# A change to a kernel

A Trainium2 kernel in Tile. Each change is traced through the code before it is run; then its result is given, and at the end why.

## The inputs

From the reference program:

~~~python
kernel_name = 'mk_decoder_postln_d1_seqx_r2_1d0daa'
~~~

The reference program's inputs, by name, type and shape:

~~~text
x: float32 [8, 224, 512]
ctx_768: float32 [8, 750, 384]
L0_attn_norm_w: float32 [512]
L0_attn_Wq: float32 [512, 1024]
L0_attn_Wkv: float32 [512, 2048]
L0_attn_Wo: float32 [1024, 512]
L0_attn_q_gamma: float32 [16, 64]
L0_attn_k_gamma: float32 [16, 64]
L0_xattn_Wq: float32 [512, 1024]
L0_xattn_Wk: float32 [384, 1024]
L0_xattn_Wv: float32 [384, 1024]
L0_xattn_Wo: float32 [1024, 512]
L0_xattn_bo: float32 [512]
L0_ffn_w_gate: float32 [2048, 512]
L0_ffn_w_up: float32 [2048, 512]
L0_ffn_w_down: float32 [512, 2048]
~~~

## The kernel

This version passes the check below. Parts that the changes do not touch are left out, as marked.

~~~python
from contextlib import ExitStack
import concourse.bass as bass
import concourse.tile as tile
from concourse import mybir
from concourse._compat import with_exitstack
from concourse.masks import make_identity
F32 = mybir.dt.float32
BF16 = mybir.dt.bfloat16
AF = mybir.ActivationFunctionType
ALU = mybir.AluOpType
AX = mybir.AxisListType
PSUM = bass.MemoryType.PSUM
ENGINES = {
    mybir.EngineType.PE,
    mybir.EngineType.DVE,
    mybir.EngineType.Activation,
    mybir.EngineType.Pool,
}
B, S, DIM = 8, 224, 512
SC, CD = 750, 384
HEADS, DH = 16, 64
INNER = HEADS * DH
HID = 2048
P = 128
Q32 = 32
KEYS = ((0, P), (P, S - P))
NT = len(KEYS)
NX = B * S // P
KD = DIM // P
KC = CD // P
NPAIR = HEADS // 2
CT = 125
NCT = SC // CT
HALF = SC // 2
QH = 4
NCHUNK = 4
CHUNK = DIM * HID // P // NCHUNK
PIECE = 1024
SOFTCLAMP = 50.0
SCALE = DH**-0.5
RMS_EPS = 1.1920928955078125e-07
LN_EPS = 1e-5
CLIP = 1e-5
ROUND = 12582912.0
@with_exitstack
def decoder_block(ctx: ExitStack, tc: tile.TileContext, a: dict, out: bass.AP):
    nc = tc.nc
    const = ctx.enter_context(tc.tile_pool(name="const", bufs=1))
    resid = ctx.enter_context(tc.tile_pool(name="resid", bufs=1))
    wpool = ctx.enter_context(tc.tile_pool(name="weights", bufs=4))
    stat = ctx.enter_context(tc.tile_pool(name="stat", bufs=4))
    x = [resid.tile([P, DIM], F32, name=f"x{i}") for i in range(NX)]
    x_in = a["x"].rearrange("b s d -> (b s) d")
    x_out = out.rearrange("b s d -> (b s) d")
    def load_x(i):
        nc.sync.dma_start(out=x[i], in_=x_in[i * P : (i + 1) * P, :])
    def load_w(name, k, n, part=0):
        w = wpool.tile([P, k, n], F32, tag="w", name=name)
        src = a[name][:, part * n : (part + 1) * n].rearrange("(k p) n -> p k n", p=P)
        for c in range(0, n, 512):
            nc.sync.dma_start(out=w[:, :, c : c + 512], in_=src[:, :, c : c + 512])
        return w
    ws = [wpool.tile([P, KD, INNER], F32, tag="w", name=n) for n in ("wq", "wk", "wv")]
    def load_cols(j, c0, c1):
        name, at = (("attn_Wq", 0), ("attn_Wkv", 0), ("attn_Wkv", INNER))[j]
        src = a[name].rearrange("(k p) n -> p k n", p=P)
        nc.sync.dma_start(out=ws[j][:, :, c0:c1], in_=src[:, :, at + c0 : at + c1])
    norm_w = const.tile([P, KD, 1], F32, name="norm_w")
    nc.sync.dma_start(out=norm_w[:, :, 0], in_=a["norm_w"])
    load_x(0)
    load_cols(0, 0, P)
# ... lines 72 to 74 left out
    gam = const.tile([P, 2, NPAIR, 1], F32, name="gam")
    nc.sync.dma_start(out=gam[:, 0, :, 0], in_=a["q_gamma"])
    nc.sync.dma_start(out=gam[:, 1, :, 0], in_=a["k_gamma"])
    load_cols(2, 0, 512)
    for cols in ((P, 2 * P), (2 * P, INNER)):
        for j in range(2):
            load_cols(j, *cols)
    for i in range(4, NX // 2):
        load_x(i)
    load_cols(2, 512, INNER)
    wq, wk, wv = ws
    for i in range(NX // 2, NX):
        load_x(i)
    wo = load_w("attn_Wo", INNER // P, DIM)
    ident = const.tile([P, P], F32, name="ident")
    make_identity(nc, ident)
    ident16 = const.tile([P, P], BF16, name="ident16")
    nc.vector.tensor_copy(ident16, ident)
    mhalf = const.tile([P, 1], F32, name="mhalf")
    nc.gpsimd.memset(mhalf, -0.5)
    ones = const.tile([P, P], F32, name="ones")
    nc.gpsimd.memset(ones, 1.0)
    gscale = const.tile([P, 2, NPAIR, 1], F32, name="gscale")
    def rsqrt(y, v):
        nc.gpsimd.tensor_tensor(
            y, v, mhalf.to_broadcast([P, v.shape[-1]]), ALU.pow
        )
    def statistics(y, mv, ve):
        st = stat.tile([P, 6], F32, name="ln_st")
        nc.vector.bn_stats(st, y)
        nc.vector.bn_aggr(mv, st)
        nc.vector.tensor_scalar(ve, mv[:, 1:2], LN_EPS, None, ALU.add)
    def layernorm(tiles):
        n = len(tiles)
        mv = stat.tile([P, n, 2], F32, tag=f"ln_mv{n}", name="ln_mv")
        ve = stat.tile([P, n, 1], F32, tag=f"ln_ve{n}", name="ln_ve")
        rs = stat.tile([P, n, 1], F32, tag=f"ln_rs{n}", name="ln_rs")
        for j, i in enumerate(tiles):
            statistics(x[i], mv[:, j, :], ve[:, j, :])
        rsqrt(rs[:, :, 0], ve[:, :, 0])
        def scale():
            for j, i in enumerate(tiles):
                nc.vector.tensor_scalar(
                    x[i], x[i], mv[:, j, 0:1], rs[:, j, :], ALU.subtract, ALU.mult
                )
        return scale
    def pieces(i):
        at = i * P
        while at < (i + 1) * P:
            b = at // S
            n = min((i + 1) * P, (b + 1) * S) - at
            yield b, at - b * S, at - i * P, n
            at += n
# ... lines 128 to 130 left out
    completes = [range(S * b // P, S * (b + 1) // P) for b in range(B)]
    def key_pieces(i):
        for b, c, at, n in pieces(i):
            while n:
                kt = c // P
                row = c % P
                m = min([n, P - row] + [64 if s == 64 else 32 for s in (row, at) if s])
                yield b, kt, row, at, m
                c, at, n = c + m, at + m, n - m
    def project_out(ps, oT, w, i, name, pairs=(0, NPAIR), mm=None):
        if pairs[0] == 0:
            mm = ps.tile([P, DIM], F32, tag="mm", name=name)
# ... lines 143 to 155 left out
    G = 2 * S
    NG = B // 2
    NS = NG * NPAIR
    NB = S // Q32
    TAIL = G % P
# ... lines 161 to 163 left out
    with tc.tile_pool(name="a_sb", bufs=2) as sb, tc.tile_pool(
        name="a_mm", bufs=3, space=PSUM
    ) as ps_mm, tc.tile_pool(name="a_sc", bufs=2, space=PSUM) as ps_sc, tc.tile_pool(
        name="a_ov", bufs=1, space=PSUM
    ) as ps_ov, tc.manual_schedule(engines=ENGINES):
        xnT = sb.tile([P, KD, 2 * G], F32, name="xnT", bufs=1)
        rms = stat.tile([P, NX], F32, name="rms", bufs=1)
        rms_rs = stat.tile([P, NX], F32, name="rms_rs", bufs=1)
        trs, mms = {}, {}
        xn, qk, sq_qk, inv, v, oT, rcs = {}, {}, {}, {}, {}, {}, {}
        prs = [sb.tile([P, 2, NT, S], F32, name=f"pr{i}", bufs=1) for i in range(2)]
        for pr in prs:
            nc.gpsimd.memset(pr[KEYS[1][1] :, :, 1], 0.0)
        def square(i):
            sq = sb.tile([P, DIM], F32, name="sq_x", bufs=1)
            nc.scalar.activation(sq, x[i], AF.Square, accum_out=rms[:, i : i + 1])
        def rms_norms(i0, i1):
            r = rms[:, i0:i1]
            nc.vector.tensor_scalar(r, r, 1.0 / DIM, RMS_EPS, ALU.mult, ALU.add)
            rsqrt(rms_rs[:, i0:i1], r)
        def scale_x(i, eng=None):
            xn[i] = sb.tile([P, DIM], F32, name="xn")
            rs = rms_rs[:, i : i + 1]
            if eng is None:
                nc.scalar.activation(xn[i], x[i], AF.Identity, scale=rs)
            else:
                eng.tensor_scalar(xn[i], x[i], rs, None, ALU.mult)
        def transpose_xn(i):
            y = xn.pop(i)
            trs[i] = tr = ps_mm.tile([P, KD, P], F32, tag="mm", name="tr_x")
            for k in range(KD):
                nc.tensor.transpose(tr[:, k, :], y[:, k * P : (k + 1) * P], ident)
        def copy_xn(i):
            c = i * P % (2 * G)
            nc.vector.tensor_tensor(
                xnT[:, :, c : c + P], trs.pop(i), norm_w.to_broadcast([P, KD, P]),
                ALU.mult,
            )
        def project_qk(m):
            for w in range(2):
                block_qk(m, w, (0, G))
        def block_qk(m, w, cols):
            g, hp = divmod(m, NPAIR)
            c0, c1 = cols
            if (w, c0) == (0, 0):
                qk[m] = sb.tile([P, 2, G], F32, name="qk", bufs=3)
                sq_qk[m] = sb.tile([P, 2, G], F32, name="sq_qk")
            if c0 == 0:
                mms[w] = ps_mm.tile([P, G], F32, tag="mm", name="mm_qk")
# ... lines 213 to 224 left out
        def head_norms(m):
            quarter = sb.tile([P, 4 * NB], F32, name="nm_q", bufs=1)
# ... lines 227 to 230 left out
            other = sb.tile([P, 4 * NB], F32, name="nm_o", bufs=1)
# ... lines 232 to 238 left out
            inv[m] = sb.tile([P, 2, 2 * NB, 1], F32, name="nm_i")
            rsqrt(inv[m].rearrange("p w b o -> p (w b o)"), quarter)
        def scale_qk(m):
            rb, r = sq_qk.pop(m), inv.pop(m)
            for w in range(2):
                nc.vector.transpose(rb[:, w], r[:, w].to_broadcast([P, 2 * NB, Q32]))
            for w in range(2):
                nc.vector.scalar_tensor_tensor(
                    qk[m][:, w], qk[m][:, w], gscale[:, w, m % NPAIR, :], rb[:, w],
                    ALU.mult, ALU.mult,
                )
        def project_v(i, c):
            mm = ps_mm.tile([P, 512], F32, tag="mm", name="mm_v")
# ... lines 252 to 260 left out
            for b, kt, row, at, n in key_pieces(i):
                if (b, c) not in v:
                    v[b, c] = sb.tile([P, NT, 512], F32, name="v", bufs=6)
                nc.scalar.copy(v[b, c][row : row + n, kt, :], mm[at : at + n, :])
        def self_scores(m):
            qT, kT = qk[m][:, 0], qk[m][:, 1]
            scs = []
            for u in range(2):
                sc = ps_sc.tile([P, 2, 512], F32, name="sc_a")
# ... lines 270 to 291 left out
        def inverse_sums(m):
            quarter = sb.tile([P, 2, 2, NB, NT, P // Q32], F32, name="sm_q", bufs=1)
# ... lines 294 to 305 left out
            tot = sb.tile([Q32, 2, 2, NB], F32, name="sm_t", bufs=1)
# ... lines 307 to 310 left out
            isum = sb.tile([P, 2, 2 * NB, 1], F32, name="sm_i", bufs=1)
# ... lines 312 to 320 left out
            rcs[m] = sb.tile([P, 2, S], F32, name="rc_a", bufs=1)
# ... lines 322 to 328 left out
        def self_values(m):
            g, hp = divmod(m, NPAIR)
            ov = ps_ov.tile([P, 2, 256], F32, name="ov_a")
            for u in range(2):
                vt, pr = v[2 * g + u, hp // 4], prs[u]
                for kt, (_, n) in enumerate(KEYS):
                    for j in range(2):
                        h0, c = j * DH, (2 * hp + j) % 8 * DH
                        nc.tensor.matmul(
                            ov[h0 : h0 + DH, u, :S],
                            lhsT=vt[:n, kt, c : c + DH],
                            rhs=pr[:n, j, kt, :],
                            start=(kt == 0),
                            stop=(kt == NT - 1),
                        )
            oT[m] = sb.tile([P, 2, S], F32, name="oT", bufs=14)
            nc.vector.tensor_tensor(oT[m], ov[:, :, :S], rcs.pop(m), ALU.mult)
            if g % 2 == 0:
                if hp == 0:
                    tails[g] = sb.tile([P, NPAIR, TAIL], F32, name="oT_tail", bufs=1)
                nc.gpsimd.tensor_copy(tails[g][:, hp, :], oT[m][:, 1, S - TAIL :])
        def self_output(g, i, hp0=0, hp1=NPAIR):
            if hp0 == 0:
                outs[i] = ps_mm.tile([P, DIM], F32, tag="mm", name="mm_o")
            mm = outs[i]
            at = i * P - g * G
            for hp in range(hp0, hp1):
                o = oT[g * NPAIR + hp].rearrange("p u q -> p (u q)")
                if at < 0:
                    parts = ((0, tails[g - 1][:, hp, :]), (TAIL, o[:, : P - TAIL]))
                else:
                    parts = ((0, o[:, at : at + P]),)
                for row, lhsT in parts:
                    nc.tensor.matmul(
                        mm[row : row + lhsT.shape[-1], :],
                        lhsT=lhsT,
                        rhs=wo[:, hp, :],
                        start=(hp == 0),
                        stop=(hp == NPAIR - 1),
                    )
            if hp1 < NPAIR:
                return
            nc.vector.tensor_tensor(x[i], mm, x[i], ALU.add)
            due.append(i)
        tails, outs, due, scales = {}, {}, [], []
        for i in range(4):
            square(i)
        rms_norms(0, 1)
# ... lines 377 to 392 left out
        block_qk(0, 1, (0, G))
        nc.vector.tensor_scalar(gscale, gam, 1.0, DH**0.5, ALU.add, ALU.mult)
        head_norms(0)
        project_v(0, 0)
# ... lines 397 to 403 left out
        for m in range(NS):
            g, hp = divmod(m, NPAIR)
            if m > 0:
                self_values(m - 1)
            self_scores(m)
            for i in due:
                scales.append(layernorm([i]))
            due.clear()
            if m + 1 < NS:
                scale_qk(m + 1)
            if m + 2 < NS:
                project_qk(m + 2)
            sums = inverse_sums(m)
            next(sums)
            if m + 2 < NS:
                head_norms(m + 2)
            c = 1 - hp // 4
            tiles = opened[g + hp // 4] if g + hp // 4 < NG else ()
            if hp % 4 < len(tiles):
                project_v(tiles[hp % 4], c)
            for _ in sums:
                pass
            for f in scales:
                f()
            scales.clear()
            ahead = opened[g + 1] if g + 1 < NG else ()
            if 2 <= hp < 2 + len(ahead):
                transpose_xn(ahead[hp - 2])
                copy_xn(ahead[hp - 2])
            if hp in out_at[g]:
                self_output(g - 1, closed[g - 1][out_at[g].index(hp)])
            if hp == 0:
                for i in ahead:
                    square(i)
                if ahead:
                    rms_norms(ahead[0], ahead[-1] + 1)
            if 1 <= hp < 1 + len(ahead):
                scale_x(ahead[hp - 1])
            if m == NS - 3:
                xwk = load_w("xattn_Wk", KC, INNER)
                xwq = load_w("xattn_Wq", KD, INNER)
                xwv = load_w("xattn_Wv", KC, INNER)
        last = closed[NG - 1]
        for i in last[:2]:
            self_output(NG - 1, i, 0, NPAIR - 1)
        self_values(NS - 1)
        for i in last[:2]:
            self_output(NG - 1, i, NPAIR - 1)
        for i in last[2:]:
            self_output(NG - 1, i)
        for i in due:
            layernorm([i])()
    wmean = const.tile([P, 3], F32, name="wmean")
    wscale = const.tile([P, 3], F32, name="wscale")
    parts = const.tile([P, 3, NCHUNK], F32, name="w_parts")
    dram = ctx.enter_context(tc.tile_pool(name="dram", bufs=1, space=bass.MemoryType.DRAM))
    ternary = [dram.tile([P, NCHUNK, CHUNK], BF16, name=f"tern{i}") for i in range(3)]
    wdeq = const.tile([P, 3], F32, name="wdeq")
    rounder = const.tile([P, 1], F32, name="rounder")
    nc.vector.memset(rounder, ROUND)
    unrounder = const.tile([P, 1], F32, name="unrounder")
    nc.vector.memset(unrounder, -ROUND)
    ln_mv = const.tile([P, NX, 2], F32, name="ln_mvs")
    ln_ve = const.tile([P, NX, 1], F32, name="ln_ves")
    ln_rs = const.tile([P, NX, 1], F32, name="ln_rss")
    x_mx = const.tile([P, NX, 1], F32, name="x_mx")
    x_qs = const.tile([P, NX, 1], F32, name="x_qs")
    x_deq = const.tile([P, NX, 2], F32, name="x_deq")
    quant = ctx.enter_context(tc.tile_pool(name="quant", bufs=1, reuse_waits="tile"))
    xqTs = {}
    def roots(i0, i1):
        rsqrt(ln_rs[:, i0:i1, 0], ln_ve[:, i0:i1, 0])
    def normalise_x(i):
        nc.vector.tensor_scalar(
            x[i], x[i], ln_mv[:, i, 0:1], ln_rs[:, i, :], ALU.subtract, ALU.mult
        )
        nc.vector.tensor_reduce(
            x_mx[:, i, :], x[i], AX.X, ALU.max, apply_absolute_value=True
        )
    def row_scale(qs, mx):
        nc.vector.tensor_scalar(mx, mx, CLIP, None, ALU.max)
        nc.vector.reciprocal(qs, mx)
        nc.vector.tensor_scalar(qs, qs, 127.0, None, ALU.mult)
    def row_scales(i0, i1):
        mx = x_mx[:, i0:i1, 0]
        row_scale(x_qs[:, i0:i1, 0], mx)
        for j in range(2):
            nc.vector.tensor_scalar(
                x_deq[:, i0:i1, j], mx, wdeq[:, j : j + 1], None, ALU.mult
            )
    def quantise_x(i):
        r = quant.tile([P, DIM], F32, name="xq_r")
        nc.scalar.activation(r, x[i], AF.Identity, bias=rounder, scale=x_qs[:, i, :])
        q = quant.tile([P, DIM], BF16, name="xq_q")
        nc.scalar.activation(q, r, AF.Identity, bias=unrounder)
        xqTs[i] = quant.tile([P, KD, P], BF16, name="xqT", bufs=3)
        nc.sync.dma_start_transpose(out=xqTs[i], in_=q)
    with tc.tile_pool(name="c_sb", bufs=2, reuse_waits="tile") as sb, tc.tile_pool(
        name="c_mm", bufs=7, space=PSUM, reuse_waits="tile"
    ) as ps_mm, tc.tile_pool(
        name="c_ov", bufs=1, space=PSUM, reuse_waits="tile"
    ) as ps_ov, tc.manual_schedule(engines=ENGINES):
        def load_context(b):
            cT = sb.tile([P, KC, SC], F32, name="cT", bufs=1)
            nc.sync.dma_start(
                out=cT, in_=a["ctxT"][b].rearrange("(k p) s -> p k s", p=P)
            )
            return cT
        cT = load_context(0)
        xwo = load_w("xattn_Wo", INNER // P, DIM)
        bo = sb.tile([P, DIM], F32, name="bo", bufs=1)
        nc.sync.dma_start(out=bo, in_=a["xattn_bo"].partition_broadcast(P))
        stage = sb.tile([P, 2, CHUNK], F32, name="w_stage", bufs=1)
        oT = sb.tile([P, NPAIR, 2 * S], F32, name="coT", bufs=1)
        mx = sb.tile([P, 2, S], F32, name="cmx", bufs=1)
        nc.vector.memset(mx, -3.0e38)
        csm = sb.tile([P, 2, S], F32, name="csm", bufs=1)
        nc.vector.memset(csm, 0.0)
        xT = {}
        def stage_chunk(i, c, s):
            name = ("w_gateT", "w_upT", "w_downT")[i]
            kk = (HID // P if i == 2 else KD) // NCHUNK
            nc.sync.dma_start(
                out=stage[:, s, :].rearrange("p (k n) -> p k n", k=kk),
                in_=a[name].rearrange("(k p) n -> p k n", p=P)[:, c * kk : (c + 1) * kk, :],
            )
        def weight_sum(i, c, s):
            nc.scalar.activation(
                stage[:, s, :], stage[:, s, :], AF.Abs, accum_out=parts[:, i, c : c + 1]
            )
        def weight_means():
            tot = ps_mm.tile([P, 3, NCHUNK], F32, tag="mm", name="w_tot")
            nc.tensor.matmul(
                tot.rearrange("p i c -> p (i c)"),
                lhsT=ones,
                rhs=parts.rearrange("p i c -> p (i c)"),
                start=True,
                stop=True,
            )
            nc.vector.tensor_reduce(wmean, tot, AX.X, ALU.add)
            nc.vector.tensor_scalar(
                wmean, wmean, 1.0 / (DIM * HID), CLIP, ALU.mult, ALU.max
            )
            nc.vector.reciprocal(wscale, wmean)
            nc.vector.tensor_scalar(wdeq, wmean, 1.0 / 127.0, None, ALU.mult)
        def weight_round(i, c, s, h):
            piece = stage[:, s, h * PIECE : (h + 1) * PIECE]
            nc.scalar.activation(
                piece, piece, AF.Identity, bias=rounder, scale=wscale[:, i : i + 1]
            )
            return lambda: nc.vector.tensor_scalar(
                piece, piece, ROUND - 1.0, ROUND + 1.0, ALU.max, ALU.min
            )
        def weight_store(i, c, s, h):
            piece = stage[:, s, h * PIECE : (h + 1) * PIECE]
            w = sb.tile([P, PIECE], BF16, name="w_t", bufs=1)
            nc.scalar.activation(w, piece, AF.Identity, bias=unrounder)
            nc.sync.dma_start(
                out=ternary[i][:, c, h * PIECE : (h + 1) * PIECE], in_=w
            )
        def load_ternary(i, k, n):
            w = wpool.tile([P, k, n], BF16, tag="w", name=f"ternary{i}")
            nc.sync.dma_start(
                out=w.rearrange("p k n -> p (k n)"),
                in_=ternary[i].rearrange("p c n -> p (c n)"),
            )
            return w
        def weight_steps():
            chunks = [(i, c) for i in range(3) for c in range(NCHUNK)]
            stage_chunk(*chunks[0], 0)
            for n, (i, c) in enumerate(chunks):
                yield
                if n + 1 < len(chunks):
                    stage_chunk(*chunks[n + 1], (n + 1) % 2)
                weight_sum(i, c, n % 2)
            yield
            stage_chunk(*chunks[0], 0)
            weight_means()
            before = None
            for n, (i, c) in enumerate(chunks):
                for h in range(CHUNK // PIECE):
                    yield
                    if before:
                        weight_store(*before)
                    if h == 0 and n + 1 < len(chunks):
                        stage_chunk(*chunks[n + 1], (n + 1) % 2)
                    before = (i, c, n % 2, h)
                    late.append(weight_round(*before))
            yield
            weight_store(*before)
        def transpose_x(b):
            for i in needs[b]:
                tr = ps_mm.tile([P, KD, P], F32, tag="mm", name="tr_x1")
                for k in range(KD):
                    nc.tensor.transpose(
                        tr[:, k, :], x[i][:, k * P : (k + 1) * P], ident
                    )
                for pb, c, at, n in pieces(i):
                    if pb not in xT:
                        xT[pb] = sb.tile([P, KD, S], F32, name="xT")
                    nc.scalar.copy(xT[pb][:, :, c : c + n], tr[:, :, at : at + n])
        VN = QH * DH
        def values(cT, g, v, half):
            for c0, n in ((3 * half, 2), (3 * half + 2, 1)):
                mm = ps_mm.tile([CT, 2, VN], F32, tag="mm", name="mm_v")
                for i in range(n):
                    c = c0 + i
                    for k in range(KC):
                        nc.tensor.matmul(
                            mm[:, i, :],
                            lhsT=cT[:, k, c * CT : (c + 1) * CT],
                            rhs=xwv[:, k, g * VN : (g + 1) * VN],
                            start=(k == 0),
                            stop=(k == KC - 1),
                        )
                nc.scalar.copy(v[:, c0 : c0 + n, :], mm[:, 0:n, :])
        def keys(cT, hp, kT, c):
            mm = ps_mm.tile([P, HALF], F32, tag="mm", name="mm_k")
            for k in range(KC):
                nc.tensor.matmul(
                    mm,
                    lhsT=xwk[:, k, hp * P : (hp + 1) * P],
                    rhs=cT[:, k, c * HALF : (c + 1) * HALF],
                    start=(k == 0),
                    stop=(k == KC - 1),
                )
            nc.scalar.copy(kT[:, c * HALF : (c + 1) * HALF], mm)
        def queries(xT, hp):
            qT = sb.tile([P, S], F32, name="cqT")
            mm = ps_mm.tile([P, S], F32, tag="mm", name="mm_q")
            for k in range(KD):
                nc.tensor.matmul(
                    mm,
                    lhsT=xwq[:, k, hp * P : (hp + 1) * P],
                    rhs=xT[:, k, :],
                    start=(k == 0),
                    stop=(k == KD - 1),
                )
            nc.vector.tensor_scalar(qT, mm, SCALE, None, ALU.mult)
            return qT
        def scores(kT, qT):
            pT = sb.tile([CT, 2, NCT, S], F32, name="cpT")
            m2 = sb.tile([CT, 2, 2, S], F32, name="cm2", bufs=1)
            for c2 in range(NCT // 2):
                sc = [
                    ps_mm.tile([CT, 2, S], F32, tag="mm", name=f"sc_c{j}")
                    for j in range(2)
                ]
                for i in range(2):
                    ct = 2 * c2 + i
                    for j in range(2):
                        h0 = j * DH
                        nc.tensor.matmul(
                            sc[j][:, i, :],
                            lhsT=kT[h0 : h0 + DH, ct * CT : (ct + 1) * CT],
                            rhs=qT[h0 : h0 + DH, :],
                            start=True,
                            stop=True,
                        )
                for j in range(2):
                    nc.scalar.copy(pT[:, j, 2 * c2 : 2 * c2 + 2, :], sc[j])
                    if c2 > 0:
                        nc.vector.tensor_tensor(
                            m2[:, j], sc[j], pT[:, j, 0:2, :] if c2 == 1 else m2[:, j],
                            ALU.max,
                        )
            nc.vector.tensor_tensor(
                mx[:CT], m2[:, :, 0, :], m2[:, :, 1, :], ALU.max
            )
            return pT
        def across(first, last):
            kinds = slice(1 if last else 0, 1 if first else 2)
            quarter = sb.tile([P, 2, 2 * NB], F32, name="mx_r", bufs=1)
            for k, y, op in ((0, mx, ALU.max), (1, csm, ALU.add))[kinds]:
                nc.vector.tensor_reduce(
                    quarter[:, k], y.rearrange("p j (b c) -> p (j b) c", c=Q32), AX.X, op,
                    apply_transpose=True,
                )
            side = sb.tile([Q32, 2, 2 * NB, P // Q32], F32, name="mx_s", bufs=1)
            for g in range(P // Q32):
                nc.vector.tensor_copy(
                    side[:, kinds, :, g], quarter[g * Q32 : (g + 1) * Q32, kinds]
                )
            res = sb.tile([P, 4, NB, 1], F32, name="mx_n")
            if not last:
                nc.vector.tensor_reduce(
                    res[:Q32, 1:3, :, 0].rearrange("p j b -> p (j b)"), side[:, 0], AX.X,
                    ALU.max, negate=True,
                )
            if not first:
                tot = sb.tile([Q32, 2, NB], F32, name="mx_t", bufs=1)
                nc.vector.tensor_reduce(
                    tot.rearrange("p j b -> p (j b)"), side[:, 1], AX.X, ALU.add
                )
                nc.vector.reciprocal(res[:Q32, 0:4:3, :, 0], tot)
            for g in range(1, P // Q32):
                lo, hi = (0, 3) if g == 1 else (1, 4)
                if first:
                    lo, hi = 1, 3
                elif last:
                    lo, hi = (0, 1) if g == 1 else (3, 4)
                own = slice(lo, hi)
                nc.vector.tensor_copy(
                    res[g * Q32 : (g + 1) * Q32, own, :, 0], res[:Q32, own, :, 0]
                )
            return res
        def negated_maxima(res):
            nm = ps_mm.tile([P, 2, S], F32, tag="mm", name="mx_b")
            nc.vector.transpose(
                nm.rearrange("p j q -> p (j q)"),
                res[:, 1:3].rearrange("p j b o -> p (j b) o").to_broadcast([P, 2 * NB, Q32]),
            )
            return nm
        def exponentials(pT, nm):
            psum = csm[:CT]
            for j in range(2):
                nc.vector.tensor_tensor(
                    pT[:, j],
                    pT[:, j],
                    nm[:CT, j]
                    .rearrange("p (o q) -> p o q", o=1)
                    .to_broadcast([CT, NCT, S]),
                    ALU.add,
                )
                nc.scalar.activation(pT[:, j], pT[:, j], AF.Exp)
                half = sb.tile([CT, NCT // 2, S], F32, name="csh", bufs=1)
                nc.gpsimd.tensor_tensor(half, pT[:, j, 0:3], pT[:, j, 3:6], ALU.add)
                nc.gpsimd.tensor_tensor(psum[:, j], half[:, 0], half[:, 1], ALU.add)
                nc.gpsimd.tensor_tensor(psum[:, j], psum[:, j], half[:, 2], ALU.add)
        def weighted(hp, pT, v):
            ov = ps_ov.tile([P, S], F32, name="ov_c")
            for ct in range(NCT):
                for j in range(2):
                    h0, hq = j * DH, (2 * hp + j) % QH
                    nc.tensor.matmul(
                        ov[h0 : h0 + DH, :],
                        lhsT=v[:, ct, hq * DH : (hq + 1) * DH],
                        rhs=pT[:, j, ct, :],
                        start=(ct == 0),
                        stop=(ct == NCT - 1),
                    )
            return ov
        def normalise(b, hp, ov, res):
            rc = sb.tile([P, S], F32, name="rc_c", bufs=1)
            for j in range(2):
                half = slice(j * DH, (j + 1) * DH)
                nc.vector.transpose(
                    rc[half], res[half, 3 * j].to_broadcast([DH, NB, Q32])
                )
            c = b % 2 * S
            nc.vector.tensor_tensor(oT[:, hp, c : c + S], ov, rc, ALU.mult)
        def cross_project(i, k0, k1):
            outs[i] = project_out(
                ps_mm, oT, xwo, i, "mm_co", (k0, k1), outs.get(i)
            )
        def cross_add(i):
            nc.gpsimd.tensor_tensor(x[i], x[i], bo, ALU.add)
            nc.vector.tensor_tensor(x[i], outs.pop(i), x[i], ALU.add)
            statistics(x[i], ln_mv[:, i, :], ln_ve[:, i, :])
        def cross_finish(i):
            cross_project(i, 0, NPAIR)
            cross_add(i)
        norm_at = {}
        for n, i0, i1 in ((4 * NPAIR + 2, 0, 7), (7 * NPAIR + 1, 7, NX - 3)):
            norm_at[n] = (roots, i0, i1)
            for i in range(i0, i1):
                norm_at[n + 1 + i - i0] = (normalise_x, i)
            norm_at[n + 1 + i1 - i0] = (row_scales, i0, i1)
        norm_at[6 * NPAIR] = (quantise_x, 0)
        norm_at[6 * NPAIR + 1] = (quantise_x, 1)
        units = [(b, hp) for b in range(B) for hp in range(NPAIR)]
        steps = weight_steps()
        kq, vs, outs = {}, {}, {}
        late = []
        def half_values(n):
            g = (n + 1) // 2
            if g < len(units) // 2:
                if (n + 1) % 2 == 0:
                    vs[g] = sb.tile([CT, NCT, VN], F32, name="cv")
                values(cT, g % (NPAIR // 2), vs[g], (n + 1) % 2)
        END_U = len(units) - 1
        for n in range(-1, len(units)):
            if n >= 0:
                b, hp = units[n]
                pT = scores(*kq.pop(n))
                res = across(n == 0, False)
                nm = negated_maxima(res)
                norm = norm_at.get(n)
                if norm is None or norm[0] is not roots:
                    next(steps, None)
            if n >= 1:
                ov = weighted(units[n - 1][1], got, vs[(n - 1) // 2])
            if n < END_U:
                nb, nhp = units[n + 1]
                if nhp == 0:
                    transpose_x(nb)
                kT = sb.tile([P, SC], F32, name="ckT")
                keys(cT, nhp, kT, 0)
            if n >= 0:
                exponentials(pT, nm)
                got = pT
            if n < END_U:
                keys(cT, nhp, kT, 1)
                kq[n + 1] = (kT, queries(xT[nb], nhp))
            if n >= 1:
                normalise(*units[n - 1], ov, res)
            if n < END_U:
                half_values(n)
                if nhp == NPAIR - 1 and nb + 1 < B:
                    cT = load_context(nb + 1)
            for f in late:
                f()
            late.clear()
            if n >= 0 and norm is not None:
                norm[0](*norm[1:])
            if n >= 1 and units[n - 1][1] == NPAIR - 1:
                for i in completes[units[n - 1][0]]:
                    if i != NX - 3:
                        cross_finish(i)
            if n == END_U - 1:
                wg = load_ternary(0, KD, HID)
                wu = load_ternary(1, KD, HID)
                wd = load_ternary(2, HID // P, DIM)
        cross_finish(NX - 3)
        cross_project(NX - 2, 0, NPAIR - 1)
        ov = weighted(units[END_U][1], got, vs[END_U // 2])
        normalise(*units[END_U], ov, across(False, True))
        cross_project(NX - 1, 0, NPAIR - 1)
        for i in (NX - 2, NX - 1):
            cross_project(i, NPAIR - 1, NPAIR)
            cross_add(i)
    with tc.tile_pool(name="f_sb", bufs=2, reuse_waits="tile") as sb, tc.tile_pool(
        name="f_mm", bufs=6, space=PSUM, reuse_waits="tile"
    ) as ps_mm, tc.tile_pool(
        name="f_dn", bufs=2, space=PSUM, reuse_waits="tile"
    ) as ps_dn, tc.manual_schedule(engines=ENGINES):
        hs, mhs, hqs, dns, deqs = {}, {}, {}, {}, {}
        NC = HID // 512
        END = NX - 1
        def gate_up(i, c):
            if c == 0:
                hs[i] = sb.tile([P, HID], F32, name="h")
                mhs[i] = stat.tile([P, NC], F32, name="mh_c")
            cols = slice(c * 512, (c + 1) * 512)
            acc = []
            for w in (wg, wu):
                mm = ps_mm.tile([P, 512], F32, tag="mm", name="mm_f")
                for k in range(KD):
                    nc.tensor.matmul(
                        mm,
                        lhsT=xqTs[i][:, k, :],
# ... lines 855 to 859 left out
            gate = sb.tile([P, 512], F32, name="gate", bufs=3)
# ... lines 861 to 869 left out
        def scale_h(i):
            mh = stat.tile([P, 1], F32, name="mh")
            nc.vector.tensor_reduce(
                mh, mhs[i] if i == END else hs[i], AX.X, ALU.max,
                apply_absolute_value=True,
            )
            qs = stat.tile([P, 1], F32, name="qs")
            row_scale(qs, mh)
            deq = stat.tile([P, 1], F32, name="deq2", bufs=6)
            nc.vector.tensor_scalar(deq, wdeq[:, 2:3], mh, None, ALU.mult)
            deqs[i] = qs, deq
        HALF_H = HID // 2
        def round_h(i):
            h, (qs, _) = hs[i], deqs[i]
            q = hqs[i] = sb.tile([P, HID], BF16, name="hq_q")
# ... lines 885 to 894 left out
        def quantise_h(i):
            h, q = hs.pop(i), hqs[i]
            nc.vector.tensor_scalar(
                q[:, HALF_H:], h[:, HALF_H:], ROUND, 127.0, ALU.subtract, ALU.min
            )
            hqT = sb.tile([P, HID // P, P], BF16, name="hqT", bufs=4)
            nc.sync.dma_start_transpose(out=hqT, in_=q)
            hqs[i] = hqT
        def quantise_end():
            h, (qs, _) = hs[END], deqs[END]
            q = hqs[END] = sb.tile([P, HID], BF16, name="hq_q")
# ... lines 906 to 915 left out
        def transpose_end():
            q = hqs[END]
            hqs[END] = hqT = sb.tile([P, HID // P, P], BF16, name="hqT", bufs=4)
            for g in range(2):
                tr = ps_mm.tile([P, 8, P], BF16, tag="mm", name="tr_hq")
                for j in range(8):
                    k = 8 * g + j
                    nc.tensor.transpose(tr[:, j, :], q[:, k * P : (k + 1) * P], ident16)
                nc.scalar.copy(hqT[:, 8 * g : 8 * g + 8, :], tr)
        def contract(i):
            hqT = hqs.pop(i)
            dns[i] = ps_dn.tile([P, DIM], F32, name="dn")
            for k in range(HID // P):
                nc.tensor.matmul(
                    dns[i],
                    lhsT=hqT[:, k, :],
                    rhs=wd[:, k, :],
                    start=(k == 0),
                    stop=(k == HID // P - 1),
                )
        groups = ((0, 6), (6, 9), (9, 12), (12, END), (END, NX))
        ready = []
        def add(i):
            _, deq = deqs.pop(i)
            nc.vector.scalar_tensor_tensor(
                x[i], dns.pop(i), deq, x[i], ALU.mult, ALU.add
            )
            statistics(x[i], ln_mv[:, i, :], ln_ve[:, i, :])
            for i0, i1 in groups:
                if i == i1 - 1:
                    roots(i0, i1)
                    ready.extend(range(i0, i1))
        def store(eng, n):
            for i in ready[:n]:
                eng.tensor_scalar(
                    x[i], x[i], ln_mv[:, i, 0:1], ln_rs[:, i, :], ALU.subtract, ALU.mult
                )
                nc.sync.dma_start(out=x_out[i * P : (i + 1) * P, :], in_=x[i])
            del ready[:n]
        LAG = 3
# ... lines 956 to 990 left out
):
# ... lines 992 to 994 left out
    def by_partition(v):
        return np.asarray(v).reshape(-1, P).T
# ... lines 997 to 1016 left out
    aps = {
        n: nc.dram_tensor(n, v.shape, mybir.dt.from_np(v.dtype), kind="ExternalInput").ap()
        for n, v in arrays.items()
    }
    out = nc.dram_tensor("out", (B, S, DIM), F32, kind="ExternalOutput").ap()
# ... lines 1022 to 1026 left out
~~~

## The check

Each version is built for the chip and then run in the instruction-level simulator with its race detector on. The run must end, and the outputs must be finite and agree with the reference within bounds. A version can fail by a data race, a semaphore race, a deadlock, NaN or inf, wrong values, a read of memory that it has not written, or a refusal by the build. The simulator fills memory that was never written with NaN and refuses most reads of bytes that still belong to an earlier tile. Tile gives a tile its slot at its first write; tiles of one tag take their slots in the order in which the code first writes them, while other ready work may be reordered; a deadlock over slots is found when the kernel is built.

## Change 1, to the kernel above

~~~diff
--- before.py
+++ after.py
@@ -1,4 +1,5 @@
 from contextlib import ExitStack
+from functools import partial
 import concourse.bass as bass
 import concourse.tile as tile
 from concourse import mybir
@@ -32,6 +33,7 @@
 CT = 125
 NCT = SC // CT
 HALF = SC // 2
+NSUM = 5
 QH = 4
 NCHUNK = 4
 CHUNK = DIM * HID // P // NCHUNK
@@ -85,7 +87,42 @@
     wq, wk, wv = ws
     for i in range(NX // 2, NX):
         load_x(i)
-    wo = load_w("attn_Wo", INNER // P, DIM)
+    dram = ctx.enter_context(tc.tile_pool(name="dram", bufs=1, space=bass.MemoryType.DRAM))
+    room = wpool.tile([P, KD * INNER], F32, tag="w", name="w_room")
+    sums_w = dram.tile([P, 2, NPAIR // 2, NSUM, P], F32, name="w_sums")
+    def room_load(j):
+        src = a[("xattn_Wk", "xattn_Wv")[j]].rearrange("(k p) n -> p k n", p=P)
+        nc.sync.dma_start(
+            out=room[:, : KC * INNER].rearrange("p (k n) -> p k n", k=KC), in_=src
+        )
+    def room_sums(j):
+        blk = room[:, : KC * INNER].rearrange("p (k g c n) -> p k c g n", k=KC, c=2, n=P)
+        o1, o2 = (
+            room[:, KC * INNER + i * 512 : KC * INNER + (i + 1) * 512].rearrange(
+                "p (g n) -> p g n", n=P
+            )
+            for i in range(2)
+        )
+        b = lambda k, c: blk[:, k, c]
+        sub = lambda y, p, q: nc.gpsimd.tensor_tensor(y, p, q, ALU.subtract)
+        sub(o1, b(0, 1), b(0, 0))
+        yield
+        sub(b(0, 1), b(1, 1), b(0, 1))
+        yield
+        sub(o2, b(1, 1), o1)
+        yield
+        sub(b(1, 0), b(1, 0), o2)
+        yield
+        sub(b(2, 1), b(2, 0), b(2, 1))
+        for i, y in enumerate((o1, o2, b(0, 1), b(1, 0), b(2, 1))):
+            nc.sync.dma_start(out=sums_w[:, j, :, i, :], in_=y)
+        yield
+    room_load(0)
+    room_steps = room_sums(0), room_sums(1)
+    wo = room.rearrange("p (k n) -> p k n", k=INNER // P)
+    def load_wo():
+        src = a["attn_Wo"].rearrange("(k p) n -> p k n", p=P)
+        nc.sync.dma_start(out=wo, in_=src)
     ident = const.tile([P, P], F32, name="ident")
     make_identity(nc, ident)
     ident16 = const.tile([P, P], BF16, name="ident16")
@@ -370,6 +407,36 @@
                 return
             nc.vector.tensor_tensor(x[i], mm, x[i], ALU.add)
             due.append(i)
+        ctx_even = xw = None
+        CTX = KC * SC + 4 * HALF
+        contexts = {}
+        def open_context(b, t):
+            contexts[b] = (
+                t[:, : KC * SC].rearrange("p (k r s) -> p k r s", k=KC, r=2),
+                t[:, KC * SC :].rearrange("p (i s) -> p i s", i=4),
+            )
+        def load_context(b):
+            nc.sync.dma_start(
+                out=contexts[b][0].rearrange("p k r s -> p k (r s)"),
+                in_=a["ctxT"][b].rearrange("(k p) s -> p k s", p=P),
+            )
+        def sum_context(b, i):
+            c, s = contexts[b]
+            y, p, q, op = (
+                (s[:, 0], c[:, 0, 1], c[:, 1, 1], ALU.add),
+                (s[:, 1], s[:, 0], c[:, 0, 0], ALU.subtract),
+                (s[:, 2], c[:, 0, 0], c[:, 0, 1], ALU.subtract),
+                (s[:, 3], c[:, 1, 0], s[:, 1], ALU.subtract),
+            )[i]
+            nc.gpsimd.tensor_tensor(y, p, q, op)
+        def load_blocks(j, g):
+            src = a[("xattn_Wk", "xattn_Wv")[j]].rearrange("(k p) n -> p k n", p=P)
+            c = 2 * g * P
+            nc.sync.dma_start(out=xw[:, j, 0:KC], in_=src[:, :, c : c + P])
+            nc.sync.dma_start(
+                out=xw[:, j, KC : KC + 2], in_=src[:, 1:KC, c + P : c + 2 * P]
+            )
+            nc.sync.dma_start(out=xw[:, j, KC + 2 :], in_=sums_w[:, j, g])
         tails, outs, due, scales = {}, {}, [], []
         for i in range(4):
             square(i)
@@ -439,10 +506,26 @@
                     rms_norms(ahead[0], ahead[-1] + 1)
             if 1 <= hp < 1 + len(ahead):
                 scale_x(ahead[hp - 1])
+            for _ in range({0: 2, 1: 3, 3: 2, 4: 3}.get(m, 0)):
+                next(room_steps[m // 3])
+            if m == 1:
+                room_load(1)
+            if m == 4:
+                load_wo()
             if m == NS - 3:
-                xwk = load_w("xattn_Wk", KC, INNER)
-                xwq = load_w("xattn_Wq", KD, INNER)
-                xwv = load_w("xattn_Wv", KC, INNER)
+                xw = wpool.tile([P, 2, KC + 2 + NSUM, P], F32, tag="w", name="xw")
+                xwq = wpool.tile([P, KD, INNER], F32, tag="w", name="xattn_Wq")
+                ctx_even = wpool.tile([P, CTX], F32, tag="w", name="ctx_even")
+                open_context(0, ctx_even)
+                load_context(0)
+                load_blocks(0, 0)
+                nc.sync.dma_start(
+                    out=xwq, in_=a["xattn_Wq"].rearrange("(k p) n -> p k n", p=P)
+                )
+                load_blocks(1, 0)
+            if m == NS - 1:
+                for i in range(4):
+                    sum_context(0, i)
         last = closed[NG - 1]
         for i in last[:2]:
             self_output(NG - 1, i, 0, NPAIR - 1)
@@ -456,7 +539,6 @@
     wmean = const.tile([P, 3], F32, name="wmean")
     wscale = const.tile([P, 3], F32, name="wscale")
     parts = const.tile([P, 3, NCHUNK], F32, name="w_parts")
-    dram = ctx.enter_context(tc.tile_pool(name="dram", bufs=1, space=bass.MemoryType.DRAM))
     ternary = [dram.tile([P, NCHUNK, CHUNK], BF16, name=f"tern{i}") for i in range(3)]
     wdeq = const.tile([P, 3], F32, name="wdeq")
     rounder = const.tile([P, 1], F32, name="rounder")
@@ -503,14 +585,11 @@
     ) as ps_mm, tc.tile_pool(
         name="c_ov", bufs=1, space=PSUM, reuse_waits="tile"
     ) as ps_ov, tc.manual_schedule(engines=ENGINES):
-        def load_context(b):
-            cT = sb.tile([P, KC, SC], F32, name="cT", bufs=1)
-            nc.sync.dma_start(
-                out=cT, in_=a["ctxT"][b].rearrange("(k p) s -> p k s", p=P)
-            )
-            return cT
-        cT = load_context(0)
+        ctx_odd = sb.tile([P, CTX], F32, name="ctx_odd", bufs=1)
+        for b in range(1, B):
+            open_context(b, (ctx_even, ctx_odd)[b % 2])
         xwo = load_w("xattn_Wo", INNER // P, DIM)
+        load_context(1)
         bo = sb.tile([P, DIM], F32, name="bo", bufs=1)
         nc.sync.dma_start(out=bo, in_=a["xattn_bo"].partition_broadcast(P))
         stage = sb.tile([P, 2, CHUNK], F32, name="w_stage", bufs=1)
@@ -575,7 +654,7 @@
                 yield
                 if n + 1 < len(chunks):
                     stage_chunk(*chunks[n + 1], (n + 1) % 2)
-                weight_sum(i, c, n % 2)
+                acts.append(partial(weight_sum, i, c, n % 2))
             yield
             stage_chunk(*chunks[0], 0)
             weight_means()
@@ -588,7 +667,7 @@
                     if h == 0 and n + 1 < len(chunks):
                         stage_chunk(*chunks[n + 1], (n + 1) % 2)
                     before = (i, c, n % 2, h)
-                    late.append(weight_round(*before))
+                    acts.append(lambda at=before: late.append(weight_round(*at)))
             yield
             weight_store(*before)
         def transpose_x(b):
@@ -603,31 +682,59 @@
                         xT[pb] = sb.tile([P, KD, S], F32, name="xT")
                     nc.scalar.copy(xT[pb][:, :, c : c + n], tr[:, :, at : at + n])
         VN = QH * DH
-        def values(cT, g, v, half):
-            for c0, n in ((3 * half, 2), (3 * half + 2, 1)):
-                mm = ps_mm.tile([CT, 2, VN], F32, tag="mm", name="mm_v")
-                for i in range(n):
-                    c = c0 + i
-                    for k in range(KC):
-                        nc.tensor.matmul(
-                            mm[:, i, :],
-                            lhsT=cT[:, k, c * CT : (c + 1) * CT],
-                            rhs=xwv[:, k, g * VN : (g + 1) * VN],
-                            start=(k == 0),
-                            stop=(k == KC - 1),
-                        )
-                nc.scalar.copy(v[:, c0 : c0 + n, :], mm[:, 0:n, :])
-        def keys(cT, hp, kT, c):
-            mm = ps_mm.tile([P, HALF], F32, tag="mm", name="mm_k")
-            for k in range(KC):
+        def half_products(b, j, product, dest):
+            (a11, a21), (a12, a22), (a13, a23) = (
+                [contexts[b][0][:, k, r] for r in range(2)] for k in range(KC)
+            )
+            s1, s2, s3, s4 = (contexts[b][1][:, i] for i in range(4))
+            b11, b21, b31, b22, b32, t1, t2, t3, t4n, dif = (
+                xw[:, j, i] for i in range(KC + 2 + NSUM)
+            )
+            c11, c12, c21, c22 = (dest(r, c) for r in range(2) for c in range(2))
+            part = lambda name: sb.tile([P, HALF + 9], F32, name=name, bufs=1)
+            like = lambda t: shaped(t, j)
+            m1, u2, u4 = (like(part(n)) for n in ("cm1", "cu2", "cu4"))
+            acc = [
+                like(ps_mm.tile([P, 512], F32, tag="mm", name=f"{'kv'[j]}_{n}"))
+                for n in ("x", "z", "w")
+            ]
+            x_, z_, w_ = acc
+            product(x_, a11, b11, True)
+            nc.scalar.copy(m1, x_)
+            product(z_, a12, b21, True)
+            product(z_, a13, b31, False)
+            nc.scalar.copy(c11, z_)
+            product(x_, s2, t2, False)
+            nc.scalar.copy(u2, x_)
+            product(w_, s3, t3, True)
+            product(w_, a23, b32, False)
+            nc.scalar.copy(c22, w_)
+            product(x_, s1, t1, False)
+            nc.scalar.copy(u4, x_)
+            nc.gpsimd.tensor_tensor(c11, c11, m1, ALU.add)
+            nc.gpsimd.tensor_tensor(c22, c22, u4, ALU.add)
+            yield
+            product(w_, a22, t4n, False)
+            product(w_, a23, dif, False)
+            nc.vector.tensor_tensor(c21, w_, u2, ALU.add)
+            product(x_, s4, b22, False)
+            product(x_, a13, b32, False)
+            nc.scalar.copy(c12, x_)
+            yield
+        def shaped(t, j):
+            if j == 0:
+                return t[:, :HALF]
+            return t[:CT, : NCT // 2 * P].rearrange("p (t n) -> p t n", n=P)
+        def key_product(mm, c, w, start):
+            nc.tensor.matmul(
+                mm, lhsT=w, rhs=c, start=start, stop=True, skip_group_check=True
+            )
+        def value_product(mm, c, w, start):
+            for t in range(NCT // 2):
                 nc.tensor.matmul(
-                    mm,
-                    lhsT=xwk[:, k, hp * P : (hp + 1) * P],
-                    rhs=cT[:, k, c * HALF : (c + 1) * HALF],
-                    start=(k == 0),
-                    stop=(k == KC - 1),
-                )
-            nc.scalar.copy(kT[:, c * HALF : (c + 1) * HALF], mm)
+                    mm[:, t, :], lhsT=c[:, t * CT : (t + 1) * CT], rhs=w,
+                    start=start and t == 0, stop=True, skip_group_check=True,
+                )
         def queries(xT, hp):
             qT = sb.tile([P, S], F32, name="cqT")
             mm = ps_mm.tile([P, S], F32, tag="mm", name="mm_q")
@@ -639,7 +746,7 @@
                     start=(k == 0),
                     stop=(k == KD - 1),
                 )
-            nc.vector.tensor_scalar(qT, mm, SCALE, None, ALU.mult)
+            nc.scalar.activation(qT, mm, AF.Identity, scale=SCALE)
             return qT
         def scores(kT, qT):
             pT = sb.tile([CT, 2, NCT, S], F32, name="cpT")
@@ -774,52 +881,76 @@
         units = [(b, hp) for b in range(B) for hp in range(NPAIR)]
         steps = weight_steps()
         kq, vs, outs = {}, {}, {}
-        late = []
-        def half_values(n):
-            g = (n + 1) // 2
-            if g < len(units) // 2:
-                if (n + 1) % 2 == 0:
-                    vs[g] = sb.tile([CT, NCT, VN], F32, name="cv")
-                values(cT, g % (NPAIR // 2), vs[g], (n + 1) % 2)
+        late, acts, spare = [], [], []
+        def turn_products(n):
+            if n % 2:
+                d = (n + 1) // 2
+                if d >= len(units) // 2:
+                    return iter(())
+                kT = sb.tile([P, 2, SC], F32, name="ckT", bufs=1)
+                for i in range(2):
+                    kq[n + 1 + i] = kT[:, i]
+                return half_products(
+                    units[n + 1][0], 0, key_product,
+                    lambda r, c: kT[:, c, r * HALF : (r + 1) * HALF],
+                )
+            v = vs[n // 2] = sb.tile([CT, NCT, VN], F32, name="cv", bufs=1)
+            return half_products(
+                units[n][0], 1, value_product,
+                lambda r, c: v[
+                    :, r * NCT // 2 : (r + 1) * NCT // 2, c * P : (c + 1) * P
+                ],
+            )
+        VN = QH * DH
         END_U = len(units) - 1
+        qTs = {}
+        transpose_x(0)
         for n in range(-1, len(units)):
             if n >= 0:
                 b, hp = units[n]
-                pT = scores(*kq.pop(n))
+                pT = scores(kq.pop(n), qTs.pop(n))
                 res = across(n == 0, False)
                 nm = negated_maxima(res)
                 norm = norm_at.get(n)
-                if norm is None or norm[0] is not roots:
+                if hp != NPAIR - 2 and (norm is None or norm[0] is not roots):
                     next(steps, None)
             if n >= 1:
                 ov = weighted(units[n - 1][1], got, vs[(n - 1) // 2])
+            products = turn_products(n)
+            next(products, None)
+            for f in acts:
+                f()
+            acts.clear()
             if n < END_U:
                 nb, nhp = units[n + 1]
-                if nhp == 0:
-                    transpose_x(nb)
-                kT = sb.tile([P, SC], F32, name="ckT")
-                keys(cT, nhp, kT, 0)
+                qTs[n + 1] = queries(xT[nb], nhp)
             if n >= 0:
                 exponentials(pT, nm)
                 got = pT
-            if n < END_U:
-                keys(cT, nhp, kT, 1)
-                kq[n + 1] = (kT, queries(xT[nb], nhp))
+                if hp == NPAIR - 2 and b + 1 < B:
+                    transpose_x(b + 1)
+            for _ in products:
+                pass
             if n >= 1:
                 normalise(*units[n - 1], ov, res)
-            if n < END_U:
-                half_values(n)
-                if nhp == NPAIR - 1 and nb + 1 < B:
-                    cT = load_context(nb + 1)
+            if n < END_U - 1:
+                d = (n + 1) // 2 + 1
+                if d < len(units) // 2:
+                    load_blocks((n + 1) % 2, d % (NPAIR // 2))
+            if n >= 0:
+                if hp == NPAIR - 2 and b + 2 < B:
+                    load_context(b + 2)
+                if 2 <= hp < 6 and b + 1 < B:
+                    sum_context(b + 1, hp - 2)
             for f in late:
                 f()
             late.clear()
             if n >= 0 and norm is not None:
                 norm[0](*norm[1:])
             if n >= 1 and units[n - 1][1] == NPAIR - 1:
-                for i in completes[units[n - 1][0]]:
-                    if i != NX - 3:
-                        cross_finish(i)
+                spare.extend(i for i in completes[units[n - 1][0]] if i != NX - 3)
+            if spare:
+                cross_finish(spare.pop(0))
             if n == END_U - 1:
                 wg = load_ternary(0, KD, HID)
                 wu = load_ternary(1, KD, HID)
~~~

### Trace

1. Hunks in order.
- Import of `partial`; constant `NSUM = 5`.
- Weights: the fourth `w` slot becomes `room`, with DRAM tile `sums_w` and Pool subtractions; `wo` becomes a view of `room`.
- Phase A: `open_context`, `load_context`, `sum_context`, `load_blocks`; the room steps run at m = 0, 1, 3, 4; loads of `xw`, `xwq`, `ctx_even` at m = NS-3.
- The `dram` pool moves up.
- Phase C: `ctx_odd` replaces `cT`; `acts` delays `weight_sum` and `weight_round`.
- `half_products` replaces `keys` and `values`: three `mm` banks, parts `cm1`, `cu2`, `cu4`.
- `queries` evacuates on ScalarE.
- The main loop gets paired units, an earlier `transpose_x`, and the queue `spare`.

2. Are the stored sums the ones named later? `room_sums` gives o1 = b12-b11 and b(0,1) = b22-b12. Then o2 = b22-o1, b(1,0) = b21-o2 and b(2,1) = b31-b32. The store order o1, o2, b(0,1), b(1,0), b(2,1) matches `t1, t2, t3, t4n, dif`. Each in-place subtraction overwrites a block whose old value no later line needs: b(0,0) and old b(0,1) are spent in o1 and T3, and b(1,1) stays. Names and bytes agree.

3. Generator counts: five yields, and `{0: 2, 1: 3, 3: 2, 4: 3}` gives five `next` calls for each j, with m//3 = 0, 0, 1, 1. No StopIteration arises, and the fifth call issues the five stores. `room_load(1)` and `load_wo` follow their stores in program order on the same tile, so Tile adds the waits. Room: 3·1024 + 2·512 = 4096 floats, exactly the tile. `wo` is read from g ≥ 1 (m ≥ 8) as far as `self_output(g - 1, ...)` shows; `load_wo` is at m = 4.

4. Algebra of `half_products`, with M1 = a11·b11.
- x = M1, copied to m1; z = a12·b21 + a13·b31, so c11 = z + m1.
- x += S2·T2, copied to u2; w = S3·T3 + a23·b32, copied to c22; x += S1·T1, copied to u4; c22 += u4. That equals a21·b12 + a22·b22 + a23·b32.
- w += a22·(b21-T2) + a23·(b31-b32); c21 = w + u2. The b32 term cancels.
- x += S4·b22 + a13·b32 gives c12.
`sum_context` supplies S1 = a21+a22, S2 = S1-a11, S3 = a11-a21, S4 = a12-S2. All four blocks are correct.

5. Written-bits. For values, `start=start and t == 0` clears the bank for 125 partitions, hence all four quadrants by the Trainium skill's PSUM page. Columns t = 1, 2 then find clear bits and overwrite; later products find set bits and add. Reads between accumulations are allowed by the same page when synchronised, and Tile orders PE against ScalarE within a tile. Each accumulator is a whole bank of 512 floats. `c21` takes only one PSUM input on VectorE, and the Pool adds touch SBUF only.

6. Shapes: key product [128,375]; value product [125,3,128] from 384 floats, which is why a part has `HALF + 9`. `dest` for values: `r * NCT // 2` gives 0 and 3, columns c·128. `weighted` uses (2hp+j)%4, so an even hp reads columns 0–127 and an odd hp 128–255. These agree.

7. Loop trips.
- n = -1: -1 % 2 = 1, d = 0, kq[0] and kq[1], then `load_blocks(0, 1)`.
- n = 0: scores(0), values into vs[0], then `load_blocks(1, 1)`.
- n = 1: scores(1) reads the old kT before the new one (bufs=1) is written; d = 1 uses blocks g = 1.
- n = 60: loads j = 1, d = 31. n = 61: kq[62], kq[63]. n = 62: vs[31]. n = 63: empty iterator, so `next(products, None)` is safe.
`cv` with bufs=1: `weighted(n-1)` precedes the new write at even n. Weights, keys and values are all there before use.

8. Contexts. Does `load_context(b + 2)` overwrite live data? At hp = 6 the last value products of b have been issued just before, and the last keys of b were issued at hp = 5. The sums of b+1 run at hp 2..5, after its load and before its keys at hp = 7. Context 0 is summed at m = NS-1, and context 1 is loaded at the start of phase C. Closed by the program order of these accesses on one tracked tile.

9. `xT` has two buffers, and `transpose_x(b + 1)` at hp = 6 may open xT[b+2] in the slot of xT[b]. The query for hp = 7 of b is issued earlier in that iteration, so the slot's last reader precedes. For b+1 = 4, xT[4] and xT[5] replace xT[2] and xT[3], both already spent.

10. Does `spare` delay a projection past an overwrite of `oT`? `oT` holds two batches by parity. For batch 1 the list is tiles 1 and 2: tile 1 (rows 128–255) straddles batches 0 and 1 and is popped at n = 16, before batch 2 writes parity 0 at n = 17. Tile 2 lies in batch 1 alone. The same holds for (3,4), (5,6), (8,9) and for tile 10; tile 7 does not straddle. Roots at n = 34 need tiles 0–6, and tile 6 is finished at n = 33; roots at 57 need tile 10, finished at 56.

11. Weight steps: 39 `next` calls are needed. Skipping hp = 6 leaves 56 trips, less n = 34 and 57, hence 54. Sum 11 runs in `acts` one iteration before `weight_means`. Each rounding has run its `late` clamp before the next `weight_store`, and a slot is refilled only after its store. `wdeq` exists well before n = 42. `lambda at=before` binds its value.

12. PSUM slots: tag `mm` has seven. From x through the two phases at most x, z, w, one query bank, one or two transposes and earlier `nm` appear; `nm` ends in `exponentials` before the transposes. At most six are live in program order, so no slot cycle appears.

13. The `w` slots: ctx_even, xw and xwq take the slots of wq, wk, wv, whose last reads shown precede that point; xwo follows `room`. At n = 62 the ternary weights need three slots: ctx_even was last used in batch 6, and xw and xwq were last read earlier in that iteration. No cycle.

14. Space in phase C, bytes per partition, padded to 32:
- weights 4·16384 = 65536; resid 28672; const about 2208; stat about 1216; quant 6144.
- c_sb: ctx_odd 15008, bo 2048, stage 16384, coT 14336, cmx+csm 3584, w_t 2048, xT 7168, ckT 6016, cqT 1792, cpT 21504, cm2 3584, small `mx_` tiles 896, csh 2688, rc 896, cv 6144, parts 4608, in all 108704.
Total 212480 against about 212,800, which leaves about 300. It fits, narrowly; left-out lines could add only small tiles.

15. Weighing: every new read has its writer earlier under the same tile, the algebra holds, and the slots clear. The riskiest access is the projection of a straddling tile from `oT`, closed by `spare.pop(0)` taking that tile first. The thin space margin is the remaining doubt. The forecast is a pass.

Verdict before the run: it passes the check (chance of passing: 79 in 100).

### Result

The version passed the check. It also gave the right result on a Trainium2 chip.

## Why change 1 passed

A near version deadlocked:

~~~text
DeadlockException: Deadlock detected!
Tile xT_4264 (needed by I-4265, InstTensorCopy from kernel.py::683) is waiting for a slot of tag 'xT' (without tag= or offset=, a tile's tag is its name) of pool 'c_sb' (bufs=2); all of that tag's slots are held by xT_3406, xT_3414.
If the tiles on a line above must be live at the same time, raise bufs= for their tag or give some of them another tag.
  line 1153, in kernel: with tile.TileContext(nc) as tc:
~~~

From that version to this one:

~~~diff
--- before.py
+++ after.py
@@ -915,6 +915,4 @@
                 if hp != NPAIR - 2 and (norm is None or norm[0] is not roots):
                     next(steps, None)
-                if hp == NPAIR - 2 and b + 1 < B:
-                    transpose_x(b + 1)
             if n >= 1:
                 ov = weighted(units[n - 1][1], got, vs[(n - 1) // 2])
@@ -930,4 +928,6 @@
                 exponentials(pT, nm)
                 got = pT
+                if hp == NPAIR - 2 and b + 1 < B:
+                    transpose_x(b + 1)
             for _ in products:
                 pass
~~~

The tightest place is the two-slot tag `xT`. `transpose_x(b + 1)` runs at `hp == NPAIR - 2`, one unit before batch b ends. At b = 0 tile 3 covers rows 384–511 while batch 1 ends at row 448, so that call can open xT[2] while xT[0] and xT[1] hold both slots; `needs` is left out, so this is likely, not printed.

xT[0] still has one reader: `qTs[n + 1] = queries(xT[nb], nhp)` for hp = 7, issued in the same trip. Here that line stands above `transpose_x(b + 1)`, so the last reader precedes the copy that needs the slot.

The near version called `transpose_x(b + 1)` right after `next(steps, None)`, before that query. Its message says I-4265, a tensor copy, waits for a slot of `xT` held by xT_3406 and xT_3414, likely xT[0] and xT[1]. The copy waited for a release that came only after a query placed behind it. The message gives the slot count and holders; the ordering comes from the code.

The trace in hindsight. The forecast was right. Step 9 decided it: it puts the hp = 7 query before the slot's reuse. Step 11 is false in "one iteration before `weight_means`": call 13 falls at n = 13 and call 14 at n = 15, since n = 14 has hp = 6 and is skipped; the order still holds. Step 15 named `oT` and the thin space margin as the main risks, while the near version broke at `xT`. The result settles the space doubt of step 14, whose sums recount to 212480, and the slot doubts of steps 12 and 13. Step 12's six live banks is an estimate; steps 3 and 9 lean on left-out `out_at` and `needs`.

To carry over. When a change moves a call that first writes a new tile of a full tag, check that every remaining reader of the tile whose slot it takes is issued earlier, including a reader in the same loop trip, and count tiles that straddle two batches.
